# A change to a kernel

A Trainium2 kernel in raw Bass. Each change is traced through the code before it is run; then its result is given, and at the end why.

## The inputs

From the reference program:

~~~python
kernel_name = 'mk_adj_ffn_d2_adj_r2_13e86f'
~~~

The reference program's inputs, by name, type and shape:

~~~text
x: float32 [128, 128, 128]
adj: int32 [128, 128]
L0_gnn_W: float32 [128, 128]
L0_gnn_a: float32 [256, 1]
L0_ffn_gamma: float32 [128]
L0_ffn_beta: float32 [128]
L0_ffn_Wr: float32 [128, 8]
L0_ffn_br: float32 [8]
L0_ffn_W1: float32 [8, 128, 256]
L0_ffn_b1: float32 [8, 256]
L0_ffn_W2: float32 [8, 256, 128]
L0_ffn_b2: float32 [8, 128]
L1_gnn_W: float32 [128, 128]
L1_gnn_a: float32 [256, 1]
L1_ffn_router_w: float32 [32, 128]
L1_ffn_router_b: float32 [32]
L1_ffn_W1: float32 [32, 128, 32]
L1_ffn_b1: float32 [32, 32]
L1_ffn_W2: float32 [32, 32, 128]
L1_ffn_b2: float32 [32, 128]
~~~

## The kernel

This version passes the check below. Parts that the changes do not touch are left out, as marked.

~~~python
from contextlib import ExitStack
import concourse.bass as bass
from concourse import mybir
F32 = mybir.dt.float32
F32R = mybir.dt.float32r
BF16 = mybir.dt.bfloat16
I32 = mybir.dt.int32
U32 = mybir.dt.uint32
ALU = mybir.AluOpType
ACT = mybir.ActivationFunctionType
AX = mybir.AxisListType
P = 128
NGRAPH = 128
G = 4
T = G * P
NGROUP = NGRAPH // G
E0, H0 = 8, 256
C0 = H0 // P
E1, H1 = 32, 32
NCH = E1 * H1 // P
SLOTS = 8
assert E0 == SLOTS and NCH == SLOTS
EPS = 1e-5
SLOPE = (0.2, 0.01)
MASKED = -1e30
LAG = dict(A=0, a=1, B=2, C=3, D=4, E=5, e=6, F=7, M=8, O=9)
NITER = NGROUP + LAG["O"]
NTURN = NGROUP + LAG["F"] - LAG["C"]
FIRST = 12
class At:
    def __init__(self, j, p, lag, total=NGROUP):
        self.j, self.p, self.lag, self.total = j, p, lag, total
        self.n = 2 * j + (p - lag)
        self.fixed = isinstance(j, int)
    @property
    def par(self):
        return (self.p - self.lag) % 2
    @property
    def half(self):
        return self.j + (self.p - self.lag) // 2
    def live(self):
        return not self.fixed or 0 <= self.n < self.total
    def before(self, k):
        return At(self.j, self.p, self.lag + k, self.total)
    def count(self, per, k):
        if not self.fixed:
            return per * self.n + k
        if self.n < 0:
            return None
        return per * self.total if self.n >= self.total else per * self.n + k
def stages(j, p):
    at = {k: At(j, p, lag) for k, lag in LAG.items()}
    at["W"] = At(j, p, LAG["C"], NTURN)
    return at
def program(nc, x, adj, W_0, a_0, gamma, beta, Wr, br, W1_0, b1_0, W2_0, b2_0,
            W_1, a_1, rw, rb, W1_1, b1_1, W2_1, b2_1, out):
    ctx = ExitStack()
    with ctx:
        def sb(name, shape, dt=F32):
            return ctx.enter_context(nc.sbuf_tensor(name, shape, dt))
        def pb(name):
            return ctx.enter_context(nc.psum_tensor(name, [P, T], F32))
        sems = {}
        def sem(name):
            if name not in sems:
                sems[name] = ctx.enter_context(nc.semaphore(name))
            return sems[name]
        def after(eng, name, g, per=1, k=1):
            v = g.count(per, k)
            if v is not None:
                eng.wait_ge(sem(name), v)
        def started(eng):
            eng.wait_ge(sem("ident"), 1)
        WHI, WLO = 3 * E1, 3 * E1 + E0
        ident = sb("ident", [P, P])
        identb = sb("identb", [P, P], BF16)
        mask = [sb(f"mask{l}", [P, P], BF16) for l in range(2)]
        Wg = [sb(f"Wg{l}", [P, P + 1]) for l in range(2)]
# ... lines 79 to 81 left out
        gcol = sb("gcol", [P, 1])
        bcol = sb("bcol", [P, 1])
        b1col = sb("b1col", [P, E0 * C0])
        b1row = sb("b1row", [E0 * C0, P])
        wr_sb = sb("wr_sb", [P, E0])
        brow = sb("brow", [P, E0])
        rw_row = sb("rw_row", [E1, P])
        rwT = sb("rwT", [P, E1])
        rbrow = sb("rbrow", [P, E1])
        iota_i = sb("iota_i", [P, E1], I32)
        iota = sb("iota", [P, E1])
        neghalf = sb("neghalf", [P, G])
        w1hi = sb("w1hi", [P, E0 * H0], F32R)
        w1lo = sb("w1lo", [P, E0 * H0], F32R)
        w2hi = sb("w2hi", [P, E0 * C0, P], F32R)
        w2lo = sb("w2lo", [P, E0 * C0, P], F32R)
        b2col = sb("b2col", [P, E0])
        b2row = sb("b2row", [E0, P])
        spread = sb("spread", [P, E0 * P], F32R)
        v1hi = sb("v1hi", [P, E1 * H1], F32R)
        v1lo = sb("v1lo", [P, E1 * H1], F32R)
        v2hi = sb("v2hi", [P, NCH, P], F32R)
        v2lo = sb("v2lo", [P, NCH, P], F32R)
        c2 = sb("c2", [64, P], F32R)
        sel = sb("sel", [P, E1 * H1], F32R)
        x0 = [sb(f"x0_{p}", [P, G, P]) for p in range(2)]
        x0k = [sb(f"x0k_{p}", [P, G, P]) for p in range(2)]
        x1 = [sb(f"x1_{p}", [P, G, P]) for p in range(2)]
        x2 = [sb(f"x2_{p}", [P, G, P]) for p in range(2)]
        x3 = [sb(f"x3_{p}", [P, G, P]) for p in range(2)]
        st = {k: sb(f"st{k}", [P, G, 6]) for k in "ACEF"}
        mv = {k: sb(f"mv{k}", [P, G, 2]) for k in "ACEF"}
        ve = {k: sb(f"ve{k}", [P, G]) for k in "ACEF"}
# ... lines 115 to 124 left out
        pr = {k: sb(f"pr{k}", [P, G, P]) for k in "BF"}
        rsum = {k: sb(f"rsum{k}", [P, G]) for k in "BF"}
        rinv = {k: sb(f"rinv{k}", [P, G]) for k in "BF"}
        z = {k: sb(f"z{k}", [P, G, P]) for k in "BF"}
# ... lines 129 to 145 left out
        with ExitStack() as early:
            def raw(name, shape, dt=F32):
                return early.enter_context(nc.sbuf_tensor(name, shape, dt))
# ... lines 149 to 159 left out
            adj_i = raw("adj_i", [P, P], I32)
            adj_f = raw("adj_f", [P, P])
            adj_m = raw("adj_m", [P, 2, P])
        prT = {k: sb(f"prT{k}", [P, T]) for k in "BF"}
        fin = [sb(f"fin{p}", [P, G, P]) for p in range(2)]
        hid = [[sb(f"hid{s}{c}", [P, T]) for c in range(C0)] for s in range(2)]
        hhi = [[sb(f"hhi{s}{c}", [P, T], F32R) for c in range(C0)] for s in range(2)]
# ... lines 167 to 172 left out
        ZB = [pb("Z0"), pb("Z1")]
        YB = pb("Y")
        OB = pb("O")
        TP0 = pb("TP0")
        TP1 = pb("TP1")
        HB = pb("H")
        SB = pb("S")
        TPB = dict(A=TP0, B=TP0, C=TP0, E=TP1, F=TP1)
        def g4(t):
            return t[:, :].rearrange("p (g f) -> p g f", g=G)
        def each(body):
            def run(eng, *a):
                for i in range(FIRST):
                    body(i // 2, i % 2)
                with eng.Fori(FIRST // 2, NGROUP // 2) as j:
                    for p in range(2):
                        body(j, p)
                for i in range(NGROUP, NITER):
                    body(i // 2, i % 2)
            return run
        def h3(k):
            return (HB if k == "A" else TP1)[:, 0:(G - 1) * (P + 1)].rearrange("p (g f) -> p g f", g=G - 1)
        def h4(k):
            n = "AE".index(k) * (P + 1)
            return TP0[:, n:n + P + 1]
        def l2_done(eng, g, s):
            if s >= 2:
                after(eng, "d_l2", g, E0, s - 1)
            else:
                after(eng, "d_l2", g.before(1), E0, E0 + s - 1)
        def m2_done(eng, g, s):
            if s >= 2:
                after(eng, "m_l2", g, NCH, s - 1)
            else:
                after(eng, "m_l2", g.before(1), NCH, NCH + s - 1)
        NCONST = 19
        xg = x.rearrange("(n g) t f -> n t g f", g=G)
        og = out.rearrange("(n g) t f -> n t g f", g=G)
        block = ctx.enter_context(nc.Block())
        @block.sync
        def _(sp):
            def const(dst, src):
                sp.dma_start(dst, src).then_inc(sem("const_in"), 16)
            const(adj_i[:, :], adj)
            const(Wg[0][:, 0:P], W_0)
            const(Wg[1][:, 0:P], W_1)
            for l, a in enumerate((a_0, a_1)):
                const(arow[:, l, :, :], a.rearrange("(o k f) u -> o k (f u)", o=1, k=2).broadcast_to([P, 2, P]))
            const(gcol[:, :], gamma.rearrange("(p u) -> p u", u=1))
            const(bcol[:, :], beta.rearrange("(p u) -> p u", u=1))
            const(b1row[:, :], b1_0.rearrange("e (c p) -> (e c) p", c=C0))
            const(wr_sb[:, :], Wr)
            const(brow[:, :], br.rearrange("(u e) -> u e", u=1).broadcast_to([P, E0]))
            const(rw_row[:, :], rw)
            const(rbrow[:, :], rb.rearrange("(u e) -> u e", u=1).broadcast_to([P, E1]))
            const(w1raw[:, :].rearrange("p (e h) -> p e h", e=E0), W1_0.rearrange("e d h -> d e h"))
            const(w2raw[:, :, :], W2_0.rearrange("e (c p) d -> p (e c) d", c=C0))
            const(v1raw[:, :].rearrange("p (e h) -> p e h", e=E1), W1_1.rearrange("e d h -> d e h"))
            const(v2raw[:, :, :], W2_1.rearrange("(c q) h d -> (q h) c d", c=NCH))
            for r in range(2):
                const(c2raw[32 * r:32 * r + 32, :], b2_1)
            const(b2row[:, :], b2_0)
            for r in range(2):
                sp.dma_start(selraw[32 * r:32 * r + 32, :].rearrange("e (f h) -> e f h", f=E1),
                             b1_1.rearrange("e (u h) -> e u h", u=1).broadcast_to([E1, E1, H1])).then_inc(sem("b1_in"), 16)
            def load(g):
                if g.before(2).live():
                    sp.wait_ge(sem(f"kept{g.par}"), 16 * g.half)
                sp.dma_start(x0[g.par][:, :, :], xg[g.n]).then_inc(sem(f"x0_in{g.par}"), 16)
            @each
            def body(j, p):
                g = At(j, p, LAG["A"])
                if g.live():
                    load(g)
                g = At(j, p, LAG["a"])
                if g.live():
                    if g.before(2).live():
                        after(sp, "x1", g.before(2))
                    else:
                        after(sp, "xnA", g)
                    sp.dma_start(x0k[g.par][:, :, :], x0[g.par][:, :, :]).then_inc(sem(f"kept{g.par}"), 16)
                g = At(j, p, LAG["O"])
                if g.live():
                    after(sp, "fin", g)
                    sp.dma_start(og[g.n], fin[g.par][:, :, :]).then_inc(sem(f"stored{g.par}"), 16)
            body(sp)
            for p in range(2):
                sp.wait_ge(sem(f"stored{p}"), 16 * (NGROUP // 2))
        @block.gpsimd
        def _(pool):
            pool.memset(neghalf[:, :], -0.5)
            pool.memset(ident[:, :], 0.0).then_inc(sem("zeroed"), 1)
            pool.wait_ge(sem("zeroed"), 1)
            pool.affine_select(out=ident[:, :], in_=ident[:, :], compare_op=ALU.not_equal, fill=1.0, base=0,
                               pattern=[[-1, P]], channel_multiplier=1).then_inc(sem("ident"), 1)
            for r in range(2):
                pool.wait_ge(sem("spread_raw"), r + 1)
                part = spread_f[:, :].rearrange("r (e p) -> r e p", e=E0)
                pool.affine_select(out=part, in_=part, compare_op=ALU.not_equal, fill=1.0, base=-(WHI, WLO)[r],
                                   pattern=[[-1, E0], [0, P]], channel_multiplier=1).then_inc(sem("spread_raw"), 1)
            pool.wait_ge(sem("spread_raw"), 3)
            pool.iota(iota_i[:, :], pattern=[[1, E1]], base=0, channel_multiplier=0).then_inc(sem("iota"), 1)
            pool.wait_ge(sem("b1_in"), 32)
            pool.wait_ge(sem("masked"), 1)
            pool.wait_ge(sem("iota"), 1)
            for r in range(3):
                if r:
                    pool.wait_ge(sem("sel_raw"), r)
                part = selraw[32 * r:32 * r + 32, :].rearrange("e (f h) -> e f h", f=E1)
                pool.affine_select(out=part, in_=part, compare_op=ALU.is_equal, fill=0.0, base=0,
                                   pattern=[[-1, E1], [0, H1]], channel_multiplier=1).then_inc(sem("sel_raw"), 1)
            def rstd(k, g):
                started(pool)
                after(pool, f"moments{k}", g)
                pool.tensor_scalar(ve[k][:, :], mv[k][:, :, 1], EPS, None, ALU.add).then_inc(sem(f"var_eps{k}"), 1)
                after(pool, f"var_eps{k}", g)
                if k != "C":
                    after(pool, f"xn{k}", g.before(1))
                    pool.tensor_tensor(rs[k][:, :], ve[k][:, :], neghalf[:, :], ALU.pow).then_inc(sem(f"rstd{k}"), 1)
                    return
                c = [v2t[:, n, :] for n in range(4)]
                pool.tensor_tensor(c[0], ve[k][:, :], neghalf[:, :], ALU.pow).then_inc(sem("second"), 1)
                after(pool, "second", g, 5, 1)
                pool.tensor_tensor(c[1], c[0], c[0], ALU.mult).then_inc(sem("second"), 1)
                after(pool, "second", g, 5, 2)
                pool.tensor_tensor(c[2], c[1], mv[k][:, :, 1], ALU.mult).then_inc(sem("second"), 1)
                started(pool)
                after(pool, "second", g, 5, 3)
                pool.tensor_scalar(c[1], c[2], EPS, None, ALU.add).then_inc(sem("second"), 1)
                after(pool, "second", g, 5, 4)
                pool.tensor_tensor(c[3], c[1], neghalf[:, :], ALU.pow).then_inc(sem("second"), 1)
                after(pool, "second", g, 5, 5)
                after(pool, f"xn{k}", g.before(1))
                pool.tensor_tensor(rs[k][:, :], c[0], c[3], ALU.mult).then_inc(sem(f"rstd{k}"), 1)
            @each
            def body(j, p):
                at = stages(j, p)
                for s in range(SLOTS):
                    g = at["D"]
                    if g.live():
                        after(pool, "hhi1", g, E0, s + 1)
                        l2_done(pool, g, s)
                        pool.tensor_tensor(hlo[s % 2][1][:, :], hid[s % 2][1][:, :], hhi[s % 2][1][:, :].bitcast(F32),
                                           ALU.subtract).then_inc(sem("hlo1"), 1)
                    for k, slot in (("C", 2), ("F", 4), ("E", 5)):
                        if s == slot and at[k].live():
                            rstd(k, at[k])
                    g, e = (at["D"].before(1), SLOTS - 1) if s == 0 else (at["D"], s - 1)
                    if g.live() and e >= 1:
                        after(pool, "ym", g, SLOTS, e + 1)
                        if e >= 2:
                            after(pool, "ysum", g, SLOTS - 1, e - 1)
                        to = acc[g.par]
                        pool.tensor_tensor(to[:, :], to[:, :], ym[e % 2][:, :], ALU.add).then_inc(sem("ysum"), 1)
                    if s == 0 and at["A"].live():
                        rstd("A", at["A"])
            body(pool)
        @block.scalar
        def _(act):
            def xT_out(k, g):
                after(act, f"xn_ps{k}", g)
                if k in "AE":
                    after(act, f"s_ps{k}", g.before(1))
                    act.activation(xnT[k][:, :], TPB[k][:, :], ACT.Copy).then_inc(sem(f"xnT{k}"), 1)
                    return
                after(act, f"lg_ps{k}", g.before(1))
                after(act, f"xlo{k}", g.before(1))
                user, n = ("d_l1", E0 * C0) if k == "C" else ("m_l1", NCH)
                if k == "C":
                    act.activation(xnT[k][:, :], TPB[k][:, :], ACT.Identity, scale=gcol[:, 0:1], bias=bcol[:, 0:1])
                    after(act, user, g.before(2), n, n)
                    act.activation(xhi[k][g.par][:, :], TPB[k][:, :], ACT.Identity, scale=gcol[:, 0:1],
                                   bias=bcol[:, 0:1]).then_inc(sem(f"xnT{k}"), 1)
                else:
                    act.activation(xnT[k][:, :], TPB[k][:, :], ACT.Copy)
                    after(act, user, g.before(2), n, n)
                    act.activation(xhi[k][g.par][:, :], TPB[k][:, :], ACT.Copy).then_inc(sem(f"xnT{k}"), 1)
            def h_out(k, g):
                after(act, f"h_ps{k}", g)
                after(act, f"att_ps{'B' if k == 'A' else 'F'}", g.before(2))
                act.activation(hg[k][g.par][:, 0:G - 1, :], h3(k)[:, :, 0:P], ACT.Copy)
                act.activation(hg[k][g.par][:, G - 1, :], h4(k)[:, 0:P], ACT.Copy).then_inc(sem(f"h{k}"), 1)
            def prT_out(k, g):
                after(act, f"pr_ps{k}", g)
                after(act, f"att_ps{k}", g.before(1))
                act.activation(prT[k][:, :], TP1[:, :], ACT.Copy).then_inc(sem(f"prT{k}"), 1)
            def exps(at):
                for k, src in (("F", "E"), ("B", "A")):
                    g = at[k]
                    if g.live():
                        after(act, f"score{src}", g)
                        after(act, f"pr_ps{k}", g.before(1))
                        after(act, f"rsum{k}", g.before(1))
                        act.activation(pr[k][:, :, :], sc[src][:, :, :], ACT.Exp).then_inc(sem(f"pr{k}"), 1)
                g = at["C"]
                if g.live():
                    after(act, "zneg", g)
                    act.activation(zneg[:, :, :], zneg[:, :, :], ACT.Exp).then_inc(sem("eneg"), 1)
            @each
            def body(j, p):
                at = stages(j, p)
                for s in range(SLOTS):
                    g = at["D"]
                    if g.live():
                        for c in range(C0):
# ... lines 378 to 383 left out
                            act.activation(hid[s % 2][c][:, :], ZB[c][:, :], ACT.Gelu,
                                           bias=b1col[:, n:n + 1]).then_inc(sem("gelu"), 1)
                        for c in range(C0):
                            after(act, "gelu", g, E0 * C0, C0 * s + c + 1)
                            l2_done(act, g, s)
                            act.activation(hhi[s % 2][c][:, :], hid[s % 2][c][:, :], ACT.Copy).then_inc(sem(f"hhi{c}"), 1)
                    g = at["M"]
                    if g.live():
# ... lines 392 to 395 left out
                    if g.live():
# ... lines 397 to 399 left out
                        else:
                            after(act, "ym", g.before(1), E0, E0 + s - 1)
                        act.activation(wb[s % 2][:, :], ZB[1][:, :], ACT.Copy).then_inc(sem("wb"), 1)
                    g = at["M"].before(1)
                    if s == 0 and g.live():
# ... lines 405 to 429 left out
                    if s == 7:
# ... lines 431 to 433 left out
                        if g.live():
                            after(act, "wo_ps", g)
                            after(act, "wb_ps", at["C"].before(2), E0, E0)
                            after(act, "m_l1", at["F"].before(2), NCH, NCH)
                            after(act, "m_l2", at["F"].before(2), NCH, NCH)
                            act.activation(woT[g.par][:, :], TP0[:, :], ACT.Copy).then_inc(sem("woT"), 1)
            body(act)
        @block.vector
        def _(dve):
            steps = [0]
            def link(ins):
                steps[0] += 1
                ins.then_inc(sem("setup_v"), 1)
                dve.wait_ge(sem("setup_v"), steps[0])
            dve.memset(selraw[96:P, :], 0.0)
            dve.memset(selraw[64:96, :], MASKED).then_inc(sem("masked"), 1)
            dve.memset(ones[:, :], 1.0)
            dve.memset(wo[:, :, :], 0.0)
            dve.memset(spread_f[:, :], 0.0).then_inc(sem("spread_raw"), 1)
            dve.wait_ge(sem("const_in"), 16 * NCONST)
            dve.tensor_copy(adj_f[:, :], adj_i[:, :])
            dve.tensor_copy(w1hi[:, :], w1raw[:, :])
            dve.tensor_copy(v1hi[:, :], v1raw[:, :])
            dve.tensor_copy(w2hi[:, :, :], w2raw[:, :, :])
            dve.tensor_copy(v2hi[:, :, :], v2raw[:, :, :])
            dve.tensor_copy(c2hi[:, :], c2raw[:, :])
            link(dve.tensor_tensor(wprod[:, 0, :, :], Wg[0][:, 0:P].unsqueeze(1).broadcast_to([P, 2, P]), arow[:, 0, :, :], ALU.mult))
            link(dve.tensor_tensor(wprod[:, 1, :, :], Wg[1][:, 0:P].unsqueeze(1).broadcast_to([P, 2, P]), arow[:, 1, :, :], ALU.mult))
            dve.tensor_tensor(w1lo[:, :], w1raw[:, :], w1hi[:, :].bitcast(F32), ALU.subtract)
            dve.tensor_tensor(v1lo[:, :], v1raw[:, :], v1hi[:, :].bitcast(F32), ALU.subtract)
            dve.tensor_tensor(w2lo[:, :, :], w2raw[:, :, :], w2hi[:, :, :].bitcast(F32), ALU.subtract)
            dve.tensor_tensor(v2lo[:, :, :], v2raw[:, :, :], v2hi[:, :, :].bitcast(F32), ALU.subtract)
            dve.tensor_copy(c2[0:32, :], c2hi[0:32, :].bitcast(F32))
            dve.tensor_tensor(c2[32:64, :], c2raw[32:64, :], c2hi[32:64, :].bitcast(F32), ALU.subtract)
            dve.tensor_scalar(adj_m[:, 0, :], adj_f[:, :], 0.0, 1.0, ALU.is_gt, ALU.subtract)
            link(dve.tensor_scalar(adj_m[:, 1, :], adj_f[:, :], 0.0, 1.0, ALU.not_equal, ALU.subtract))
            for l in range(2):
                dve.tensor_scalar(mask[l][:, :], adj_m[:, l, :], -MASKED, None, ALU.mult)
            link(dve.reduce_sum(wa[:, :, :], wprod[:, :, :, :], AX.X))
            for l in range(2):
                dve.tensor_copy(Wg[l][:, P:P + 1], wa[:, l, 0:1])
                dve.tensor_scalar(wa2rep[l][:, :], ones[:, :], wa[:, l, 1:2], None, ALU.mult)
            dve.wait_ge(sem("ident"), 1)
            dve.tensor_copy(identb[:, :], ident[:, :])
            dve.wait_ge(sem("iota"), 1)
            dve.tensor_copy(iota[:, :], iota_i[:, :])
            dve.wait_ge(sem("spread_raw"), 3)
            dve.tensor_copy(spread[:, :], spread_f[:, :])
            dve.wait_ge(sem("sel_raw"), 3)
            link(dve.tensor_copy(selhi[:, :], selraw[:, :]))
            dve.tensor_copy(sel[0:32, :], selhi[0:32, :].bitcast(F32))
            dve.tensor_tensor(sel[32:64, :], selraw[32:64, :], selhi[32:64, :].bitcast(F32), ALU.subtract)
            dve.tensor_copy(sel[64:P, :], selhi[64:P, :].bitcast(F32)).then_inc(sem("consts"), 1)
            dve.wait_ge(sem("cols_ps"), 1)
            dve.tensor_copy(rwT[:, :], TP0[:, 0:E1])
            dve.tensor_copy(b2col[:, :], TP0[:, E1 + E0 * C0:E1 + E0 * C0 + E0])
            dve.tensor_copy(b1col[:, :], TP0[:, E1:E1 + E0 * C0]).then_inc(sem("cols"), 1)
            dve.wait_ge(sem("cols"), 1)
            def stats(k, g, xin):
                for n in range(G):
                    last = dve.bn_stats(st[k][:, n, :], xin[:, n, :])
                last.then_inc(sem(f"stats{k}"), 1)
                started(dve)
                after(dve, f"stats{k}", g)
                after(dve, f"rstd{k}", g.before(1))
                for n in range(G):
                    last = dve.bn_aggr(mv[k][:, n, :], st[k][:, n, :])
                last.then_inc(sem(f"moments{k}"), 1)
            def norm(k, g, xin):
                after(dve, f"rstd{k}", g)
                after(dve, f"xn_ps{k}", g.before(1))
                for n in range(G):
                    last = dve.tensor_scalar(xn[k][:, n, :], xin[:, n, :], mv[k][:, n, 0:1], rs[k][:, n:n + 1],
                                             ALU.subtract, ALU.mult)
                last.then_inc(sem(f"xn{k}"), 1)
            def s1_out(k, g):
                after(dve, f"h_ps{k}", g)
                after(dve, f"raw{k}", g.before(1))
                dve.tensor_copy(s1[k][:, 0:G - 1], h3(k)[:, :, P])
                dve.tensor_copy(s1[k][:, G - 1:G], h4(k)[:, P:P + 1]).then_inc(sem(f"s1{k}"), 1)
            def raw_scores(k, g):
                after(dve, f"s1{k}", g)
                after(dve, f"s_ps{k}", g)
                after(dve, f"leaky{k}", g.before(1))
                dve.tensor_tensor(tt[k][:, :, :], g4(SB), s1[k][:, :].unsqueeze(2).broadcast_to([P, G, P]),
                                  ALU.add).then_inc(sem(f"raw{k}"), 1)
            def scores(k, g):
                l = "AE".index(k)
                after(dve, f"raw{k}", g)
                after(dve, f"pr{'B' if k == 'A' else 'F'}", g.before(1))
                dve.scalar_tensor_tensor(sc[k][:, :, :], tt[k][:, :, :], SLOPE[l], tt[k][:, :, :], ALU.mult,
                                         ALU.max).then_inc(sem(f"leaky{k}"), 1)
                after(dve, f"leaky{k}", g)
                dve.reduce_max(em[k][:, :], sc[k][:, :, :], AX.X).then_inc(sem(f"rowmax{k}"), 1)
                after(dve, f"rowmax{k}", g)
                dve.tensor_tensor(sc[k][:, :, :], sc[k][:, :, :], em[k][:, :].unsqueeze(2).broadcast_to([P, G, P]),
                                  ALU.subtract).then_inc(sem(f"score{k}"), 1)
            def row_sums(k, g):
                after(dve, f"pr{k}", g)
                dve.reduce_sum(rsum[k][:, :], pr[k][:, :, :], AX.X).then_inc(sem(f"rsum{k}"), 1)
                after(dve, f"rsum{k}", g)
                after(dve, f"z{k}", g.before(1))
                dve.reciprocal(rinv[k][:, :], rsum[k][:, :]).then_inc(sem(f"rinv{k}"), 1)
            def attended(k, g):
                after(dve, f"rinv{k}", g)
                after(dve, f"att_ps{k}", g)
                if k == "B":
                    after(dve, "x1a", g.before(1))
                dve.tensor_tensor(z[k][:, :, :], g4(HB), rinv[k][:, :].unsqueeze(2).broadcast_to([P, G, P]),
                                  ALU.mult).then_inc(sem(f"z{k}"), 1)
                after(dve, f"z{k}", g)
# ... lines 545 to 561 left out
            def body(j, p):
                at = stages(j, p)
                A, B, C, D, E, F, M, O, W = (at[k] for k in "ABCDEFMOW")
                for s in range(SLOTS):
# ... lines 566 to 638 left out
                                                     ALU.add).then_inc(sem("x3"), 1)
# ... lines 640 to 657 left out
                    if s == 5:
                        if C.live():
                            after(dve, "xnTC", C)
                            after(dve, "d_l1", C.before(2), E0 * C0, E0 * C0)
                            dve.tensor_tensor(xlo["C"][C.par][:, :], xnT["C"][:, :], xhi["C"][C.par][:, :].bitcast(F32),
                                              ALU.subtract).then_inc(sem("xloC"), 1)
                            logits("C", C, brow, E0)
                            after(dve, "tanh", C.before(1))
                            dve.tensor_tensor(dif[:, :], top["C"][:, :, 0], top["C"][:, :, 1], ALU.subtract).then_inc(sem("dif"), 1)
                            after(dve, "idfC", C)
                            for n in range(2):
                                dve.tensor_tensor(oh2[:, n, :, :], iota[:, 0:E0].unsqueeze(1).broadcast_to([P, G, E0]),
                                                  idf["C"][:, :, n:n + 1].broadcast_to([P, G, E0]),
                                                  ALU.is_equal).then_inc(sem("oh2"), 1)
                    if s == 6:
                        if F.live():
                            after(dve, "xnTF", F)
                            after(dve, "m_l1", F.before(2), NCH, NCH)
                            dve.tensor_tensor(xlo["F"][F.par][:, :], xnT["F"][:, :], xhi["F"][F.par][:, :].bitcast(F32),
                                              ALU.subtract).then_inc(sem("xloF"), 1)
                            logits("F", F, rbrow, E1)
                            after(dve, "idfF", F)
# ... lines 680 to 686 left out
                        if C.live():
# ... lines 688 to 701 left out
                            dve.tensor_tensor(wo[:, :, WLO:WLO + E0], wgt[:, :, :], wo[:, :, WHI:WHI + E0],
                                              ALU.subtract).then_inc(sem("wcat"), 1)
                    if s == 7:
                        if B.live():
                            attended("B", B)
                            after(dve, "x1", B.before(1))
                            dve.tensor_scalar(zneg[:, :, :], z["B"][:, :, :], 0.0, None, ALU.min).then_inc(sem("zneg"), 1)
                        if at["e"].live():
                            scores("E", at["e"])
            body(dve)
        @block.tensor
        def _(pe):
            pe.wait_ge(sem("ident"), 1)
            pe.wait_ge(sem("const_in"), 16 * NCONST)
            pe.transpose(TP0[:, 0:E1], rw_row[:, :], ident[0:E1, 0:E1])
            pe.transpose(TP0[:, E1:E1 + E0 * C0], b1row[:, :], ident[0:E0 * C0, 0:E0 * C0])
            pe.transpose(TP0[:, E1 + E0 * C0:E1 + E0 * C0 + E0], b2row[:, :],
                         ident[0:E0, 0:E0]).then_inc(sem("cols_ps"), 1)
            pe.wait_ge(sem("consts"), 1)
            pe.wait_ge(sem("cols"), 1)
            def turn(bank, src, done, n=P):
                for q in range(G):
                    last = pe.transpose(bank[0:n, q * P:(q + 1) * P], src[:, q, :], ident[:, :])
                last.then_inc(sem(done), 1)
            def rows(k, g):
                after(pe, f"xn{k}", g)
                turn(TPB[k], xn[k], f"xn_ps{k}")
            def front_h(k, g):
                l = "AE".index(k)
                after(pe, f"xnT{k}", g)
                for q in range(G):
                    to = h3(k)[:, q, :] if q < G - 1 else h4(k)
                    last = pe.matmul(to, xnT[k][:, q * P:(q + 1) * P], Wg[l][:, :], start=(q in (0, G - 1)),
                                     stop=(q >= G - 2), skip_group_check=True)
                last.then_inc(sem(f"h_ps{k}"), 1)
            def front_s(k, g):
                l = "AE".index(k)
                pe.matmul(SB[:, :], wa2rep[l][:, :], xnT[k][:, :], start=True, stop=False)
                pe.matmul(g4(SB), identb[:, :], mask[l][:, :].unsqueeze(1).broadcast_to([P, G, P]), start=False,
                          stop=True).then_inc(sem(f"s_ps{k}"), 1)
            def attend(k, src, g):
                after(pe, f"prT{k}", g)
                for q in range(G):
                    last = pe.matmul(HB[:, q * P:(q + 1) * P], prT[k][:, q * P:(q + 1) * P], hg[src][g.par][:, q, 0:P],
                                     start=(q == 0), stop=(q == G - 1), skip_group_check=True)
                last.then_inc(sem(f"att_ps{k}"), 1)
            def route(k, g, w, n):
                after(pe, f"xnT{k}", g)
                for q in range(G):
                    last = pe.matmul(SB[:, q * n:(q + 1) * n], xnT[k][:, q * P:(q + 1) * P], w[:, :],
                                     start=(q == 0), stop=(q == G - 1), skip_group_check=True)
                last.then_inc(sem(f"lg_ps{k}"), 1)
            @each
            def body(j, p):
                at = stages(j, p)
                A, B, C, D, E, F, M, O, W = (at[k] for k in "ABCDEFMOW")
                def split(out_, w_hi, w_lo, k, g, stop, done):
                    hi, lo = xhi[k][g.par], xlo[k][g.par]
                    pe.matmul(out_[:, :], w_hi, hi[:, :], start=True, stop=False)
                    pe.matmul(out_[:, :], w_lo, hi[:, :], start=False, stop=False)
                    last = pe.matmul(out_[:, :], w_hi, lo[:, :], start=False, stop=stop)
                    if stop:
                        last.then_inc(sem(done), 1)
                def z_free(bank, s, first):
                    if first and bank == 0:
                        after(pe, "gelu", D, E0 * C0, C0 * s)
                        after(pe, "rlo", M, NCH, s)
                    elif first:
                        after(pe, "wb", D, E0, s)
                    elif bank == 0:
                        after(pe, "gelu", D, E0 * C0, C0 * s + 1)
                        after(pe, "rlo", M, NCH, s)
                    else:
                        after(pe, "gelu", D, E0 * C0, C0 * (s + 1))
                def first_layer(s, c):
                    n = C0 * s + c
                    z_free(c, s, True)
                    w = slice(n * P, (n + 1) * P)
                    split(ZB[c], w1hi[:, w], w1lo[:, w], "C", D, True, "d_l1")
# ... lines 781 to 801 left out
                def free(bank, n):
                    for m, (name, g) in enumerate(users[bank]):
                        after(pe, name, g if m < n else g.before(1))
                def second_chunk(g, c):
                    if c == 0:
                        after(pe, "oT", g.before(1))
                    after(pe, "rlo", g, NCH, c + 1)
                    pe.matmul(OB[:, :], v2hi[:, c, :], rhi[c % 2][:, :], start=(c == 0), stop=False)
                    pe.matmul(OB[:, :], v2lo[:, c, :], rhi[c % 2][:, :], start=False, stop=False)
                    last = pe.matmul(OB[:, :], v2hi[:, c, :], rlo[c % 2][:, :], start=False, stop=False)
                    if c == NCH - 1:
                        last = pe.matmul(OB[:, :], c2[:, :], woT[g.par][0:2 * E1, :], start=False, stop=True)
                    last.then_inc(sem("m_l2"), 1)
# ... lines 815 to 911 left out
                            after(pe, "wcat", C)
                            after(pe, "ohc", F)
                            turn(TP0, wo, "wo_ps")
            body(pe)
_INS = ["x", "adj", "L0_gnn_W", "L0_gnn_a", "L0_ffn_gamma", "L0_ffn_beta", "L0_ffn_Wr", "L0_ffn_br", "L0_ffn_W1",
        "L0_ffn_b1", "L0_ffn_W2", "L0_ffn_b2", "L1_gnn_W", "L1_gnn_a", "L1_ffn_router_w", "L1_ffn_router_b",
        "L1_ffn_W1", "L1_ffn_b1", "L1_ffn_W2", "L1_ffn_b2"]
def kernel(**inputs):
# ... lines 920 to 924 left out
    for name in _INS:
        a = np.ascontiguousarray(inputs[name])
        arrays[f"in_{name}"] = a
        args.append(nc.dram_tensor(f"in_{name}", a.shape, mybir.dt.from_np(a.dtype), kind="ExternalInput").ap())
    o = nc.dram_tensor("out", [NGRAPH, P, P], F32, kind="ExternalOutput").ap()
# ... lines 930 to 933 left out
~~~

## The check

Each version is built for the chip and then run in the instruction-level simulator with its race detector on. The run must end, and the outputs must be finite and agree with the reference within bounds. A version can fail by a data race, a semaphore race, a deadlock, NaN or inf, wrong values, a read of memory that it has not written, or a refusal by the build. The simulator fills memory that was never written with NaN and refuses most reads of bytes that still belong to an earlier tile.

## Change 1, to the kernel above

~~~diff
--- before.py
+++ after.py
@@ -108,7 +108,7 @@
         x0k = [sb(f"x0k_{p}", [P, G, P]) for p in range(2)]
         x1 = [sb(f"x1_{p}", [P, G, P]) for p in range(2)]
         x2 = [sb(f"x2_{p}", [P, G, P]) for p in range(2)]
-        x3 = [sb(f"x3_{p}", [P, G, P]) for p in range(2)]
+        prT = {k: sb(f"prT{k}", [P, T]) for k in "BF"}
         st = {k: sb(f"st{k}", [P, G, 6]) for k in "ACEF"}
         mv = {k: sb(f"mv{k}", [P, G, 2]) for k in "ACEF"}
         ve = {k: sb(f"ve{k}", [P, G]) for k in "ACEF"}
@@ -160,7 +160,7 @@
             adj_i = raw("adj_i", [P, P], I32)
             adj_f = raw("adj_f", [P, P])
             adj_m = raw("adj_m", [P, 2, P])
-        prT = {k: sb(f"prT{k}", [P, T]) for k in "BF"}
+        x3 = [sb(f"x3_{p}", [P, G, P]) for p in range(2)]
         fin = [sb(f"fin{p}", [P, G, P]) for p in range(2)]
         hid = [[sb(f"hid{s}{c}", [P, T]) for c in range(C0)] for s in range(2)]
         hhi = [[sb(f"hhi{s}{c}", [P, T], F32R) for c in range(C0)] for s in range(2)]
@@ -181,8 +181,10 @@
         def g4(t):
             return t[:, :].rearrange("p (g f) -> p g f", g=G)
         def each(body):
-            def run(eng, *a):
+            def run(eng, before={}):
                 for i in range(FIRST):
+                    if i in before:
+                        before[i]()
                     body(i // 2, i % 2)
                 with eng.Fori(FIRST // 2, NGROUP // 2) as j:
                     for p in range(2):
@@ -205,36 +207,39 @@
                 after(eng, "m_l2", g, NCH, s - 1)
             else:
                 after(eng, "m_l2", g.before(1), NCH, NCH + s - 1)
-        NCONST = 19
+        NGRAPHIN, NMIXIN = 5, 14
         xg = x.rearrange("(n g) t f -> n t g f", g=G)
         og = out.rearrange("(n g) t f -> n t g f", g=G)
         block = ctx.enter_context(nc.Block())
         @block.sync
         def _(sp):
-            def const(dst, src):
-                sp.dma_start(dst, src).then_inc(sem("const_in"), 16)
-            const(adj_i[:, :], adj)
-            const(Wg[0][:, 0:P], W_0)
-            const(Wg[1][:, 0:P], W_1)
+            def graph_const(dst, src):
+                sp.dma_start(dst, src).then_inc(sem("graph_in"), 16)
+            def mix_const(dst, src):
+                sp.dma_start(dst, src).then_inc(sem("mix_in"), 16)
+            graph_const(adj_i[:, :], adj)
+            graph_const(Wg[0][:, 0:P], W_0)
+            graph_const(Wg[1][:, 0:P], W_1)
             for l, a in enumerate((a_0, a_1)):
-                const(arow[:, l, :, :], a.rearrange("(o k f) u -> o k (f u)", o=1, k=2).broadcast_to([P, 2, P]))
-            const(gcol[:, :], gamma.rearrange("(p u) -> p u", u=1))
-            const(bcol[:, :], beta.rearrange("(p u) -> p u", u=1))
-            const(b1row[:, :], b1_0.rearrange("e (c p) -> (e c) p", c=C0))
-            const(wr_sb[:, :], Wr)
-            const(brow[:, :], br.rearrange("(u e) -> u e", u=1).broadcast_to([P, E0]))
-            const(rw_row[:, :], rw)
-            const(rbrow[:, :], rb.rearrange("(u e) -> u e", u=1).broadcast_to([P, E1]))
-            const(w1raw[:, :].rearrange("p (e h) -> p e h", e=E0), W1_0.rearrange("e d h -> d e h"))
-            const(w2raw[:, :, :], W2_0.rearrange("e (c p) d -> p (e c) d", c=C0))
-            const(v1raw[:, :].rearrange("p (e h) -> p e h", e=E1), W1_1.rearrange("e d h -> d e h"))
-            const(v2raw[:, :, :], W2_1.rearrange("(c q) h d -> (q h) c d", c=NCH))
-            for r in range(2):
-                const(c2raw[32 * r:32 * r + 32, :], b2_1)
-            const(b2row[:, :], b2_0)
-            for r in range(2):
-                sp.dma_start(selraw[32 * r:32 * r + 32, :].rearrange("e (f h) -> e f h", f=E1),
-                             b1_1.rearrange("e (u h) -> e u h", u=1).broadcast_to([E1, E1, H1])).then_inc(sem("b1_in"), 16)
+                graph_const(arow[:, l, :, :], a.rearrange("(o k f) u -> o k (f u)", o=1, k=2).broadcast_to([P, 2, P]))
+            def load_mixtures():
+                mix_const(b1row[:, :], b1_0.rearrange("e (c p) -> (e c) p", c=C0))
+                mix_const(b2row[:, :], b2_0)
+                mix_const(rw_row[:, :], rw)
+                mix_const(gcol[:, :], gamma.rearrange("(p u) -> p u", u=1))
+                mix_const(bcol[:, :], beta.rearrange("(p u) -> p u", u=1))
+                mix_const(wr_sb[:, :], Wr)
+                mix_const(brow[:, :], br.rearrange("(u e) -> u e", u=1).broadcast_to([P, E0]))
+                mix_const(rbrow[:, :], rb.rearrange("(u e) -> u e", u=1).broadcast_to([P, E1]))
+                mix_const(w1raw[:, :].rearrange("p (e h) -> p e h", e=E0), W1_0.rearrange("e d h -> d e h"))
+                mix_const(w2raw[:, :, :], W2_0.rearrange("e (c p) d -> p (e c) d", c=C0))
+                mix_const(v1raw[:, :].rearrange("p (e h) -> p e h", e=E1), W1_1.rearrange("e d h -> d e h"))
+                mix_const(v2raw[:, :, :], W2_1.rearrange("(c q) h d -> (q h) c d", c=NCH))
+                for r in range(2):
+                    mix_const(c2raw[32 * r:32 * r + 32, :], b2_1)
+                for r in range(2):
+                    sp.dma_start(selraw[32 * r:32 * r + 32, :].rearrange("e (f h) -> e f h", f=E1),
+                                 b1_1.rearrange("e (u h) -> e u h", u=1).broadcast_to([E1, E1, H1])).then_inc(sem("b1_in"), 16)
             def load(g):
                 if g.before(2).live():
                     sp.wait_ge(sem(f"kept{g.par}"), 16 * g.half)
@@ -255,7 +260,7 @@
                 if g.live():
                     after(sp, "fin", g)
                     sp.dma_start(og[g.n], fin[g.par][:, :, :]).then_inc(sem(f"stored{g.par}"), 16)
-            body(sp)
+            body(sp, {1: load_mixtures})
             for p in range(2):
                 sp.wait_ge(sem(f"stored{p}"), 16 * (NGROUP // 2))
         @block.gpsimd
@@ -272,15 +277,21 @@
                                    pattern=[[-1, E0], [0, P]], channel_multiplier=1).then_inc(sem("spread_raw"), 1)
             pool.wait_ge(sem("spread_raw"), 3)
             pool.iota(iota_i[:, :], pattern=[[1, E1]], base=0, channel_multiplier=0).then_inc(sem("iota"), 1)
-            pool.wait_ge(sem("b1_in"), 32)
-            pool.wait_ge(sem("masked"), 1)
-            pool.wait_ge(sem("iota"), 1)
-            for r in range(3):
-                if r:
-                    pool.wait_ge(sem("sel_raw"), r)
-                part = selraw[32 * r:32 * r + 32, :].rearrange("e (f h) -> e f h", f=E1)
-                pool.affine_select(out=part, in_=part, compare_op=ALU.is_equal, fill=0.0, base=0,
-                                   pattern=[[-1, E1], [0, H1]], channel_multiplier=1).then_inc(sem("sel_raw"), 1)
+            def bias_rows():
+                pool.wait_ge(sem("b1_in"), 32)
+                pool.wait_ge(sem("masked"), 1)
+                pool.wait_ge(sem("iota"), 1)
+                for r in range(3):
+                    if r:
+                        pool.wait_ge(sem("sel_raw"), r)
+                    part = selraw[32 * r:32 * r + 32, :].rearrange("e (f h) -> e f h", f=E1)
+                    pool.affine_select(out=part, in_=part, compare_op=ALU.is_equal, fill=0.0, base=0,
+                                       pattern=[[-1, E1], [0, H1]], channel_multiplier=1).then_inc(sem("sel_raw"), 1)
+            def second_lo():
+                pool.wait_ge(sem("w_hi"), 1)
+                pool.tensor_tensor(v1lo[:, :], v1raw[:, :], v1hi[:, :].bitcast(F32), ALU.subtract)
+                pool.tensor_tensor(v2lo[:, :, :], v2raw[:, :, :], v2hi[:, :, :].bitcast(F32),
+                                   ALU.subtract).then_inc(sem("v_lo"), 1)
             def rstd(k, g):
                 started(pool)
                 after(pool, f"moments{k}", g)
@@ -326,7 +337,7 @@
                         pool.tensor_tensor(to[:, :], to[:, :], ym[e % 2][:, :], ALU.add).then_inc(sem("ysum"), 1)
                     if s == 0 and at["A"].live():
                         rstd("A", at["A"])
-            body(pool)
+            body(pool, {2: bias_rows, 3: second_lo})
         @block.scalar
         def _(act):
             def xT_out(k, g):
@@ -437,7 +448,15 @@
                             after(act, "m_l1", at["F"].before(2), NCH, NCH)
                             after(act, "m_l2", at["F"].before(2), NCH, NCH)
                             act.activation(woT[g.par][:, :], TP0[:, :], ACT.Copy).then_inc(sem("woT"), 1)
-            body(act)
+            def round_weights():
+                act.wait_ge(sem("mix_in"), 16 * NMIXIN)
+                act.activation(w1hi[:, :], w1raw[:, :], ACT.Copy)
+                act.activation(w2hi[:, :, :], w2raw[:, :, :], ACT.Copy)
+                act.activation(v1hi[:, :], v1raw[:, :], ACT.Copy)
+                act.activation(v2hi[:, :, :], v2raw[:, :, :], ACT.Copy).then_inc(sem("w_hi"), 1)
+            def columns():
+                act.wait_ge(sem("cols"), 1)
+            body(act, {2: round_weights, 4: columns})
         @block.vector
         def _(dve):
             steps = [0]
@@ -445,28 +464,15 @@
                 steps[0] += 1
                 ins.then_inc(sem("setup_v"), 1)
                 dve.wait_ge(sem("setup_v"), steps[0])
-            dve.memset(selraw[96:P, :], 0.0)
-            dve.memset(selraw[64:96, :], MASKED).then_inc(sem("masked"), 1)
             dve.memset(ones[:, :], 1.0)
             dve.memset(wo[:, :, :], 0.0)
             dve.memset(spread_f[:, :], 0.0).then_inc(sem("spread_raw"), 1)
-            dve.wait_ge(sem("const_in"), 16 * NCONST)
+            dve.wait_ge(sem("graph_in"), 16 * NGRAPHIN)
             dve.tensor_copy(adj_f[:, :], adj_i[:, :])
-            dve.tensor_copy(w1hi[:, :], w1raw[:, :])
-            dve.tensor_copy(v1hi[:, :], v1raw[:, :])
-            dve.tensor_copy(w2hi[:, :, :], w2raw[:, :, :])
-            dve.tensor_copy(v2hi[:, :, :], v2raw[:, :, :])
-            dve.tensor_copy(c2hi[:, :], c2raw[:, :])
             link(dve.tensor_tensor(wprod[:, 0, :, :], Wg[0][:, 0:P].unsqueeze(1).broadcast_to([P, 2, P]), arow[:, 0, :, :], ALU.mult))
+            dve.tensor_scalar(adj_m[:, 0, :], adj_f[:, :], 0.0, 1.0, ALU.is_gt, ALU.subtract)
+            dve.tensor_scalar(adj_m[:, 1, :], adj_f[:, :], 0.0, 1.0, ALU.not_equal, ALU.subtract)
             link(dve.tensor_tensor(wprod[:, 1, :, :], Wg[1][:, 0:P].unsqueeze(1).broadcast_to([P, 2, P]), arow[:, 1, :, :], ALU.mult))
-            dve.tensor_tensor(w1lo[:, :], w1raw[:, :], w1hi[:, :].bitcast(F32), ALU.subtract)
-            dve.tensor_tensor(v1lo[:, :], v1raw[:, :], v1hi[:, :].bitcast(F32), ALU.subtract)
-            dve.tensor_tensor(w2lo[:, :, :], w2raw[:, :, :], w2hi[:, :, :].bitcast(F32), ALU.subtract)
-            dve.tensor_tensor(v2lo[:, :, :], v2raw[:, :, :], v2hi[:, :, :].bitcast(F32), ALU.subtract)
-            dve.tensor_copy(c2[0:32, :], c2hi[0:32, :].bitcast(F32))
-            dve.tensor_tensor(c2[32:64, :], c2raw[32:64, :], c2hi[32:64, :].bitcast(F32), ALU.subtract)
-            dve.tensor_scalar(adj_m[:, 0, :], adj_f[:, :], 0.0, 1.0, ALU.is_gt, ALU.subtract)
-            link(dve.tensor_scalar(adj_m[:, 1, :], adj_f[:, :], 0.0, 1.0, ALU.not_equal, ALU.subtract))
             for l in range(2):
                 dve.tensor_scalar(mask[l][:, :], adj_m[:, l, :], -MASKED, None, ALU.mult)
             link(dve.reduce_sum(wa[:, :, :], wprod[:, :, :, :], AX.X))
@@ -474,21 +480,31 @@
                 dve.tensor_copy(Wg[l][:, P:P + 1], wa[:, l, 0:1])
                 dve.tensor_scalar(wa2rep[l][:, :], ones[:, :], wa[:, l, 1:2], None, ALU.mult)
             dve.wait_ge(sem("ident"), 1)
-            dve.tensor_copy(identb[:, :], ident[:, :])
-            dve.wait_ge(sem("iota"), 1)
-            dve.tensor_copy(iota[:, :], iota_i[:, :])
-            dve.wait_ge(sem("spread_raw"), 3)
-            dve.tensor_copy(spread[:, :], spread_f[:, :])
-            dve.wait_ge(sem("sel_raw"), 3)
-            link(dve.tensor_copy(selhi[:, :], selraw[:, :]))
-            dve.tensor_copy(sel[0:32, :], selhi[0:32, :].bitcast(F32))
-            dve.tensor_tensor(sel[32:64, :], selraw[32:64, :], selhi[32:64, :].bitcast(F32), ALU.subtract)
-            dve.tensor_copy(sel[64:P, :], selhi[64:P, :].bitcast(F32)).then_inc(sem("consts"), 1)
-            dve.wait_ge(sem("cols_ps"), 1)
-            dve.tensor_copy(rwT[:, :], TP0[:, 0:E1])
-            dve.tensor_copy(b2col[:, :], TP0[:, E1 + E0 * C0:E1 + E0 * C0 + E0])
-            dve.tensor_copy(b1col[:, :], TP0[:, E1:E1 + E0 * C0]).then_inc(sem("cols"), 1)
-            dve.wait_ge(sem("cols"), 1)
+            dve.tensor_copy(identb[:, :], ident[:, :]).then_inc(sem("graph_consts"), 1)
+            def mask_rows():
+                dve.memset(selraw[96:P, :], 0.0)
+                dve.memset(selraw[64:96, :], MASKED).then_inc(sem("masked"), 1)
+                dve.wait_ge(sem("spread_raw"), 3)
+                dve.tensor_copy(spread[:, :], spread_f[:, :])
+                dve.wait_ge(sem("iota"), 1)
+                dve.tensor_copy(iota[:, :], iota_i[:, :])
+            def columns():
+                dve.wait_ge(sem("cols_ps"), 1)
+                dve.tensor_copy(rwT[:, :], YB[:, 0:E1])
+                dve.tensor_copy(b2col[:, :], YB[:, E1 + E0 * C0:E1 + E0 * C0 + E0])
+                dve.tensor_copy(b1col[:, :], YB[:, E1:E1 + E0 * C0]).then_inc(sem("cols"), 1)
+            def weights():
+                dve.wait_ge(sem("w_hi"), 1)
+                dve.tensor_copy(c2hi[:, :], c2raw[:, :])
+                dve.tensor_tensor(w1lo[:, :], w1raw[:, :], w1hi[:, :].bitcast(F32), ALU.subtract)
+                dve.tensor_tensor(w2lo[:, :, :], w2raw[:, :, :], w2hi[:, :, :].bitcast(F32), ALU.subtract)
+                dve.wait_ge(sem("sel_raw"), 3)
+                link(dve.tensor_copy(selhi[:, :], selraw[:, :]))
+                dve.tensor_copy(c2[0:32, :], c2hi[0:32, :].bitcast(F32))
+                dve.tensor_tensor(c2[32:64, :], c2raw[32:64, :], c2hi[32:64, :].bitcast(F32), ALU.subtract)
+                dve.tensor_copy(sel[0:32, :], selhi[0:32, :].bitcast(F32))
+                dve.tensor_tensor(sel[32:64, :], selraw[32:64, :], selhi[32:64, :].bitcast(F32), ALU.subtract)
+                dve.tensor_copy(sel[64:P, :], selhi[64:P, :].bitcast(F32)).then_inc(sem("mix_consts"), 1)
             def stats(k, g, xin):
                 for n in range(G):
                     last = dve.bn_stats(st[k][:, n, :], xin[:, n, :])
@@ -708,17 +724,21 @@
                             dve.tensor_scalar(zneg[:, :, :], z["B"][:, :, :], 0.0, None, ALU.min).then_inc(sem("zneg"), 1)
                         if at["e"].live():
                             scores("E", at["e"])
-            body(dve)
+            body(dve, {1: mask_rows, 2: columns, 3: weights})
         @block.tensor
         def _(pe):
             pe.wait_ge(sem("ident"), 1)
-            pe.wait_ge(sem("const_in"), 16 * NCONST)
-            pe.transpose(TP0[:, 0:E1], rw_row[:, :], ident[0:E1, 0:E1])
-            pe.transpose(TP0[:, E1:E1 + E0 * C0], b1row[:, :], ident[0:E0 * C0, 0:E0 * C0])
-            pe.transpose(TP0[:, E1 + E0 * C0:E1 + E0 * C0 + E0], b2row[:, :],
-                         ident[0:E0, 0:E0]).then_inc(sem("cols_ps"), 1)
-            pe.wait_ge(sem("consts"), 1)
-            pe.wait_ge(sem("cols"), 1)
+            pe.wait_ge(sem("graph_consts"), 1)
+            def columns():
+                pe.wait_ge(sem("mix_in"), 16 * NMIXIN)
+                pe.transpose(YB[:, 0:E1], rw_row[:, :], ident[0:E1, 0:E1])
+                pe.transpose(YB[:, E1:E1 + E0 * C0], b1row[:, :], ident[0:E0 * C0, 0:E0 * C0])
+                pe.transpose(YB[:, E1 + E0 * C0:E1 + E0 * C0 + E0], b2row[:, :],
+                             ident[0:E0, 0:E0]).then_inc(sem("cols_ps"), 1)
+            def weights():
+                pe.wait_ge(sem("cols"), 1)
+                pe.wait_ge(sem("mix_consts"), 1)
+                pe.wait_ge(sem("v_lo"), 1)
             def turn(bank, src, done, n=P):
                 for q in range(G):
                     last = pe.transpose(bank[0:n, q * P:(q + 1) * P], src[:, q, :], ident[:, :])
@@ -912,7 +932,7 @@
                             after(pe, "wcat", C)
                             after(pe, "ohc", F)
                             turn(TP0, wo, "wo_ps")
-            body(pe)
+            body(pe, {2: columns, 4: weights})
 _INS = ["x", "adj", "L0_gnn_W", "L0_gnn_a", "L0_ffn_gamma", "L0_ffn_beta", "L0_ffn_Wr", "L0_ffn_br", "L0_ffn_W1",
         "L0_ffn_b1", "L0_ffn_W2", "L0_ffn_b2", "L1_gnn_W", "L1_gnn_a", "L1_ffn_router_w", "L1_ffn_router_b",
         "L1_ffn_W1", "L1_ffn_b1", "L1_ffn_W2", "L1_ffn_b2"]
~~~

### Trace

1. The hunks, in order.
- `prT` moves before the `early` scope and `x3` after it. `x3` can now share bytes with raw tensors.
- `each.run` gains `before`: a hook issued ahead of `body` at unrolled iteration i.
- `NCONST = 19` becomes `NGRAPHIN, NMIXIN = 5, 14`.
- SP: `const_in` splits into `graph_in` and `mix_in`. Mixture loads and the `selraw` loads run at hook 1.
- Pool: `bias_rows` at hook 2. New `second_lo` at hook 3 writes `v1lo`, `v2lo` and increments `v_lo`.
- ACT: `round_weights` at hook 2 writes the four hi tensors and increments `w_hi`. Hook 4 awaits `cols`.
- DVE: graph setup ends in `graph_consts`. `mask_rows`, `columns`, `weights` sit at hooks 1, 2, 3. The DVE's own `cols` wait goes.
- PE: start awaits `graph_consts`. Transposes move from `TP0` to `YB` at hook 2. Hook 4 awaits `cols`, `mix_consts`, `v_lo`.

2. Counts. `graph_in`: adj, two W, two `arow` = 5, target 80. `mix_in`: 12 single loads plus 2 `c2raw` = 14, target 224. The sum is 19, the old `NCONST`. `b1_in` stays 32. Each wait asks for the full total, so only one set of increments meets it.

3. Stage timing. At iteration i a stage handles group n = i − lag. First live: A 0, a 1, B 2, C 3, D 4, E 5, e 6, F 7, M 8, O 9. All hooks lie below `FIRST = 12`, in the unrolled part.

4. Can the hooks block each other?
- SP hook 1 follows only `load` of group 0 and has no wait. `mix_in` and `b1_in` complete unconditionally.
- DVE hook 1 needs `spread_raw` 3 and `iota` 1, both from Pool's prologue.
- Pool hook 2 needs `b1_in`, `iota`, and `masked` from DVE hook 1, which follows DVE iteration 0 only.
- PE hook 2 and ACT hook 2 need `mix_in`.
- DVE hook 2 needs `cols_ps` from PE hook 2, which follows PE iterations 0 and 1.
- Pool hook 3 needs `w_hi` from ACT hook 2. DVE hook 3 needs `w_hi` and `sel_raw` 3 from Pool hook 2.
- Hooks 4 need hooks 2 and 3.
Every hook waits on a hook of equal or lower index. The equal case (DVE 2 on PE 2) has no return edge. Part of the bodies is left out; the printed body waits point at the same or earlier iterations. No cycle shows.

5. Graph setup on DVE. `adj_f` is written, then `link` on the first `wprod`, then `adj_m` reads it. The second `link` precedes the `mask` writes that read `adj_m` and the `reduce_sum` over `wprod`. The third precedes the reads of `wa`. PE reads `Wg`, `wa2rep`, `mask`, `identb` after `graph_consts`, posted by the last setup instruction. These chains close.

6. `round_weights`. ACT reads fp32 SBUF and writes F32R SBUF with `ACT.Copy`, an SBUF-to-SBUF activation. The Trainium skill does not say more on F32R outputs. Readers: Pool and DVE wait `w_hi`; PE waits `mix_consts` and `v_lo`, both posted after `w_hi`. `c2raw` is read by DVE after `w_hi`, itself after `mix_in` 224. `c2hi` and `selhi` are read after the `link`. The hi/lo chain is ordered.

7. Readers in iteration 3 (stage C, group 0).
- `gcol`, `bcol` in `xT_out("C")`: ACT waited `mix_in` at hook 2.
- `wr_sb` in `route`: PE waited `mix_in` at hook 2.
- `brow` in `logits`: DVE waited `cols_ps`, posted after PE's `mix_in` wait.
- `iota`: written at DVE hook 1, read at s == 5; the `link` of hook 3 lies between.
- `spread`, `sel`, `w1hi`, `w1lo`: the printed first-layer use is stage D, from iteration 4, after PE hook 4.
- `b1col` in Gelu: ACT hook 4. `b2col`: written at DVE hook 2, `link` at hook 3 follows. `rwT`: PE hook 4.
All are covered.

8. `YB`. PE writes columns 0:32, 32:48, 48:56 at hook 2; DVE reads after `cols_ps`; PE waits `cols` at hook 4. The other `YB` uses (such as `second_layer`) are left out, so its first iteration is not printed.

9. The raw tensors. In the passing version every raw read finished before `consts`, and PE held its own loop work behind it. Now the last reads are: ACT hook 2 (`w1raw`, `w2raw`, `v1raw`, `v2raw`), Pool hook 3 (`v1raw`, `v2raw`), DVE hook 3 (`w1raw`, `w2raw`, `c2raw`, `c2hi`, `selraw`, `selhi`), DVE hook 1 (`spread_f`). Tensors allocated after the scope closes can take these bytes: `x3`, `fin`, `hid`, `hhi` and those of lines 167 to 172, which are left out. Question: is one of them written before hook 3 completes?

10. The late tensors one by one.
- `prT["B"]` is first written in iteration 2. It now sits before the scope, which closes that case.
- `hid`, `hhi`: ACT, iteration 4. The waits ahead of the Gelu are left out. It reads `ZB[c]`, filled by `first_layer` after PE hook 4, which awaited `mix_consts` and `v_lo`. Both raw readers precede it through PE.
- `hhi` follows `after(act, "gelu", ...)`. `hlo[s % 2][1]` follows `hhi1`, and on Pool comes after hook 3.
- `wb` copies `ZB[1]` in the slot loop with count `E0`, its guard being left out; it depends on a PE product, and `z_free` ties it to stage D.
- `x3`, `fin`: the increment `x3` is on DVE, its stage unprinted; `fin` belongs to O, iteration 9. DVE has passed hook 3 by iteration 3. Pool's `second_lo` is ordered before any DVE work that waits on a PE result of iteration 4 or later.
- `woT` is written in iteration 3 by stage W; `acc`, `ym`, `rhi`, `rlo` come later. Where `woT` is allocated is not printed.
No printed write lands early.

11. Raw writes are also late. SP's mixture DMAs and the `selraw` memsets write raw bytes at hook 1. No printed late tensor is live in iterations 0 or 1. The memsets cover partitions 64:128 and the DMAs 0:64, disjoint. `bias_rows` touches 0:96 after both waits; rows 96:128 are read by DVE after its own earlier memset and several semaphore waits.

12. Space. `prT` holds 2 × 512 × 4 = 4096 bytes a partition, `x3` holds 2 × 4 × 128 × 4 = 4096. The swap is neutral.

13. `second_lo` on Pool: all operands in SBUF, equal start partitions, disjoint outputs, each core on its own partitions. The second instruction reads nothing that the first writes. `v_lo` fires on the second; the Trainium skill, "GPSIMD Engine Reference", has each core start an instruction after its share of the previous one.

14. Weighing. Counts agree, hooks form no cycle, and each moved constant has a wait ahead of its first printed reader. The riskiest new access is the late reading of raw tensors whose bytes `hid`, `hhi` and `x3` reuse; `pe.wait_ge(sem("mix_consts"), 1)` and `pe.wait_ge(sem("v_lo"), 1)` at hook 4 close it. The residual risk is a race or stale-tile read through an unprinted late allocation. The version is expected to pass.

Verdict before the run: it passes the check (chance of passing: 66 in 100).

### Result

The version failed with a data race.

~~~text
RaceCondition: Serialization hazard (Pool instruction with Q7 core 0 reading SBUF partitions 64-79 then Pool instruction with Q7 core 4 reading SBUF partitions 64-79): the earlier instruction is Pool instruction #18 and engine Pool is only synchronized with Pool instructions through #17 when the current instruction issues; two Q7 cores both reading, or both writing, the same 16 SBUF partitions at the same time can corrupt data and hang the Pool engine (seen on trn2 hardware). Make the Pool engine wait for the earlier instruction's completion before it issues the current one.
Earlier instruction:
I-232 :  PL TensorScalarAffineSelect wait:S[sel_raw]>=2 out=[dt.float32@selraw_set+65536:[[1024, 32], [1, 1024]]] in=[R[Pool_zero], dt.float32@selraw_set+65536:[[1024, 32], [1, 1024]]] base=0 pattern=[[-1, 32], [0, 32]] channel_multiplier=1 compare_op=AluOpType.is_equal fill_value=nan  update:S[sel_raw]++1
Current instruction:
I-235 :  PL TensorScalarPtr wait:S[momentsA]>=3 out=[dt.float32@veA_set:[[4, 128], [1, 4]]] in=[dt.float32@mvA_set+1:[[8, 128], [2, 4]], 0.00001] op0=AluOpType.add reverse0=False op1=AluOpType.bypass reverse1=False apply_transpose=False is_tensor_scalar_addr=False is_scalar_tensor_tensor=False is_tensor_tensor_scan=False negate_second_output=False  update:S[var_epsA]++1
~~~

## Trying a fix

The message pairs two Pool instructions. The earlier, #18, is the r = 2 `affine_select` of `bias_rows`, whose operand starts at partition 64, so core 0 works on 64-79. The current one is the `ve["A"]` `tensor_scalar` of `rstd` for group 2 (`momentsA` >= 3), which starts at partition 0, so core 4 works on 64-79. The loop waits `sel_raw` only up to 2, which covers Pool through #17. Formerly loop work followed `consts`, and so `sel_raw` 3. Hook 2 places `bias_rows` directly ahead of iteration 2, where `momentsA` comes from DVE before its own `sel_raw` wait. A repair can make Pool wait for the third increment before any full-height instruction. The end of `bias_rows` covers every follower. `second_lo` starts at partition 0, as do its neighbours, and needs nothing further.

~~~diff
--- before.py
+++ after.py
@@ -288,4 +288,5 @@
                     pool.affine_select(out=part, in_=part, compare_op=ALU.is_equal, fill=0.0, base=0,
                                        pattern=[[-1, E1], [0, H1]], channel_multiplier=1).then_inc(sem("sel_raw"), 1)
+                pool.wait_ge(sem("sel_raw"), 3)
             def second_lo():
                 pool.wait_ge(sem("w_hi"), 1)
~~~

Pool now waits for its own third select before the iteration 2 body, so cores 0 and 4 cannot meet on partitions 64-79. The third increment is already issued when the wait comes and no later one exists, so neither a deadlock nor a count error follows. `woT` in iteration 3 is ordered behind `second_lo` through `rstdC`. The remaining risk is a fault hidden by this one, in left-out uses of `YB` or of bytes shared with raw tensors. Chance of passing: 85 in 100.

The patched version passed the check.

The run confirms that a wait for the third `sel_raw` count ends this race, and the simulator reported no further fault; the patched version was not run on a chip. The wait cures the fault and gives up only the overlap of the last select with what follows on Pool. The forecast's "`woT` in iteration 3 is ordered behind `second_lo` through `rstdC`" likely holds, but passes through left-out lines.

## Why change 1 failed

Q7 cores are counted from the operand's start partition, by the message, and the Trainium skill, "GPSIMD Engine Reference", agrees that consecutive Pool instructions are no barrier between cores. Before the change, DVE passed `dve.wait_ge(sem("sel_raw"), 3)` in its prologue, ahead of any `momentsA` increment, so Pool's `momentsA` wait implied completion of the selects. The message says that such an overlap can corrupt data and hang the Pool engine, as seen on trn2 hardware.

The trace in hindsight. No step looked at the Pool instruction that follows `bias_rows`. Step 11 says "`bias_rows` touches 0:96 after both waits" and checks only what precedes it. Step 4 takes `sel_raw` 3 from Pool hook 2 to DVE hook 3 alone. Step 1 lists one lost wait, "The DVE's own `cols` wait goes", and misses that moving `dve.wait_ge(sem("sel_raw"), 3)` to hook 3 takes it off the path to `momentsA`.

Running Pool's iteration 2 by hand gives the pair. Step 13's "each core on its own partitions" was applied to full-width instructions only, and the 32-partition slices were never tested against it.

Step 14 ranked the reuse of raw bytes as the main risk. The patched version keeps that layout, and the simulator raised nothing there.

To carry over. When setup code moves into a pipeline loop, look for two Pool compute instructions, adjacent or not, whose different start partitions put different Q7 cores on the same 16 partitions, both reading or both writing, and find between them a wait or an explicit drain that covers the completion of the earlier one. Check also whether another engine's moved wait had been supplying that order indirectly.
